# Pair-product operands built by ScalarE and VectorE copies in place of SP-queue DMAs, with the semaphores and weight-load loop that go with them

A Trainium2 kernel in raw Bass, reviewed for correctness before it was run.

## The reference

~~~python
import numpy as np
import jax
import jax.numpy as jnp
def _softmax(x, axis=-1):
    return jax.nn.softmax(x, axis=axis)
def _gelu(x):
    return jax.nn.gelu(x, approximate=True)
def _silu(x):
    return jax.nn.silu(x)
def _sigmoid(x):
    return jax.nn.sigmoid(x)
def _layernorm(x, axis=-1, eps=1e-05):
    m = jnp.mean(x, axis=axis, keepdims=True)
    v = jnp.var(x, axis=axis, keepdims=True)
    return (x - m) / jnp.sqrt(v + eps)
def _scatter_add(tgt, idx, src, axis=0):
    return tgt.at[idx].add(src)
def _segment_sum(src, seg, n):
    return jax.ops.segment_sum(src, seg, n)
kernel_name = 'mk_rec_standalone_d1_rec_r8_9939aa'
def setup_inputs(seed: int=0):
    np.random.seed(seed)
    _w = jnp.asarray
    def _rec_inputs():
        import jax
        import jax.numpy as jnp
        _rk = jax.random.key(seed)
        r_x_dense = -0.00338568 + 1.0005 * jax.random.normal(jax.random.fold_in(_rk, 1), (1024, 13), jnp.float32)
        r_x_sparse = jnp.stack([jax.random.randint(jax.random.fold_in(jax.random.fold_in(_rk, 2), 0), (1024,), 6, 49999, jnp.int32), jax.random.randint(jax.random.fold_in(jax.random.fold_in(_rk, 2), 1), (1024,), 4, 49989, jnp.int32), jax.random.randint(jax.random.fold_in(jax.random.fold_in(_rk, 2), 2), (1024,), 0, 49999, jnp.int32), jax.random.randint(jax.random.fold_in(jax.random.fold_in(_rk, 2), 3), (1024,), 0, 49991, jnp.int32), jax.random.randint(jax.random.fold_in(jax.random.fold_in(_rk, 2), 4), (1024,), 1, 49996, jnp.int32), jax.random.randint(jax.random.fold_in(jax.random.fold_in(_rk, 2), 5), (1024,), 1, 6250, jnp.int32), jax.random.randint(jax.random.fold_in(jax.random.fold_in(_rk, 2), 6), (1024,), 0, 49994, jnp.int32), jax.random.randint(jax.random.fold_in(jax.random.fold_in(_rk, 2), 7), (1024,), 6, 49999, jnp.int32), jax.random.randint(jax.random.fold_in(jax.random.fold_in(_rk, 2), 8), (1024,), 0, 6250, jnp.int32), jax.random.randint(jax.random.fold_in(jax.random.fold_in(_rk, 2), 9), (1024,), 5, 49999, jnp.int32), jax.random.randint(jax.random.fold_in(jax.random.fold_in(_rk, 2), 10), (1024,), 2, 49994, jnp.int32), jax.random.randint(jax.random.fold_in(jax.random.fold_in(_rk, 2), 11), (1024,), 5, 49997, jnp.int32), jax.random.randint(jax.random.fold_in(jax.random.fold_in(_rk, 2), 12), (1024,), 0, 49999, jnp.int32), jax.random.randint(jax.random.fold_in(jax.random.fold_in(_rk, 2), 13), (1024,), 1, 49998, jnp.int32), jax.random.randint(jax.random.fold_in(jax.random.fold_in(_rk, 2), 14), (1024,), 1, 49994, jnp.int32), jax.random.randint(jax.random.fold_in(jax.random.fold_in(_rk, 2), 15), (1024,), 2, 6250, jnp.int32), jax.random.randint(jax.random.fold_in(jax.random.fold_in(_rk, 2), 16), (1024,), 4, 49999, jnp.int32), jax.random.randint(jax.random.fold_in(jax.random.fold_in(_rk, 2), 17), (1024,), 0, 6250, jnp.int32), jax.random.randint(jax.random.fold_in(jax.random.fold_in(_rk, 2), 18), (1024,), 1, 49998, jnp.int32), jax.random.randint(jax.random.fold_in(jax.random.fold_in(_rk, 2), 19), (1024,), 1, 49998, jnp.int32), jax.random.randint(jax.random.fold_in(jax.random.fold_in(_rk, 2), 20), (1024,), 2, 49998, jnp.int32), jax.random.randint(jax.random.fold_in(jax.random.fold_in(_rk, 2), 21), (1024,), 2, 49995, jnp.int32), jax.random.randint(jax.random.fold_in(jax.random.fold_in(_rk, 2), 22), (1024,), 3, 49998, jnp.int32), jax.random.randint(jax.random.fold_in(jax.random.fold_in(_rk, 2), 23), (1024,), 2, 49997, jnp.int32), jax.random.randint(jax.random.fold_in(jax.random.fold_in(_rk, 2), 24), (1024,), 9, 6250, jnp.int32), jax.random.randint(jax.random.fold_in(jax.random.fold_in(_rk, 2), 25), (1024,), 2, 49993, jnp.int32)], axis=1)
        return (r_x_dense, r_x_sparse)
    r_x_dense, r_x_sparse = _rec_inputs()
    def _L0_rec_setup():
        import jax, jax.numpy as jnp
        import numpy as np
        N_DENSE = 13
        N_FIELDS = 26
        VOCAB = 6250
        K = 64
        BATCH = 2048
        HID = N_FIELDS * (N_FIELDS - 1) // 2 + N_FIELDS * K + N_DENSE
        key = jax.random.key(seed)
        ks = jax.random.split(key, 7)
        x_dense = jax.random.normal(ks[0], (BATCH, N_DENSE), dtype=jnp.float32)
        x_sparse = jax.random.randint(ks[1], (BATCH, N_FIELDS), 0, VOCAB)
        lim_e = np.sqrt(6.0 / (VOCAB + K))
        emb_tables = jax.random.uniform(ks[2], (N_FIELDS, VOCAB, K), minval=-lim_e, maxval=lim_e, dtype=jnp.float32)
        lim1 = np.sqrt(1.0 / HID)
        w1 = jax.random.uniform(ks[3], (HID, HID), minval=-lim1, maxval=lim1, dtype=jnp.float32)
        b1 = jax.random.uniform(ks[4], (HID,), minval=-lim1, maxval=lim1, dtype=jnp.float32)
        w2 = jax.random.uniform(ks[5], (HID, 1), minval=-lim1, maxval=lim1, dtype=jnp.float32)
        b2 = jax.random.uniform(ks[6], (1,), minval=-lim1, maxval=lim1, dtype=jnp.float32)
        return {'x_dense': x_dense, 'x_sparse': x_sparse, 'emb_tables': emb_tables, 'w1': w1, 'b1': b1, 'w2': w2, 'b2': b2}
    _L0_rec_all = _L0_rec_setup()
    _L0_rec_in = {k: v for k, v in _L0_rec_all.items() if k in ('emb_tables', 'w1', 'b1', 'w2', 'b2')}
    del _L0_rec_all
    return {'r_x_dense': r_x_dense, 'r_x_sparse': r_x_sparse, 'L0_rec_emb_tables': _L0_rec_in['emb_tables'], 'L0_rec_w1': _L0_rec_in['w1'], 'L0_rec_b1': _L0_rec_in['b1'], 'L0_rec_w2': _L0_rec_in['w2'], 'L0_rec_b2': _L0_rec_in['b2']}
def reference(r_x_dense, r_x_sparse, L0_rec_emb_tables, L0_rec_w1, L0_rec_b1, L0_rec_w2, L0_rec_b2):
    import jax
    import jax.numpy as jnp
    def _L0_rec_ref(x_dense, x_sparse, emb_tables, w1, b1, w2, b2):
        import jax, jax.numpy as jnp
        import numpy as np
        N_DENSE = 13
        N_FIELDS = 26
        VOCAB = 6250
        K = 64
        BATCH = 2048
        HID = N_FIELDS * (N_FIELDS - 1) // 2 + N_FIELDS * K + N_DENSE
        B = x_dense.shape[0]
        field_idx = jnp.arange(N_FIELDS)
        sparse_embed = emb_tables[field_idx[None, :], x_sparse]
        z = sparse_embed.reshape(B, N_FIELDS * K)
        gram = jnp.einsum('bik,bjk->bij', sparse_embed, sparse_embed)
        iu, ju = jnp.triu_indices(N_FIELDS, k=1)
        inner = gram[:, iu, ju]
        dnn_in = jnp.concatenate([x_dense, z, inner], axis=-1)
        h = jax.nn.relu(dnn_in @ w1 + b1)
        out = jax.nn.sigmoid(h @ w2 + b2)
        return out
    y = _L0_rec_ref(r_x_dense, r_x_sparse, L0_rec_emb_tables, L0_rec_w1, L0_rec_b1, L0_rec_w2, L0_rec_b2)
    return y
_drawn_inputs = setup_inputs
def setup_inputs(seed=0):
    import zlib
    import numpy as np
    out = dict(_drawn_inputs(seed))
    spreads = {}
    factors = {'r_x_dense': 5.385,
     'L0_rec_emb_tables': 8.0,
     'L0_rec_w1': 6.286,
     'L0_rec_b1': 8.0,
     'L0_rec_w2': 7.992}
    for name, (base, spread) in spreads.items():
        noise = np.random.default_rng([zlib.crc32(name.encode()), seed]).standard_normal(out[name].shape)
        drawn = base * np.exp(spread * noise) if base else spread * noise
        out[name] = jnp.asarray(drawn.astype(out[name].dtype))
    for name, factor in factors.items():
        out[name] = (out[name] * factor).astype(out[name].dtype)
    return out
~~~

## The kernel before

This version passed the check below.

~~~python
import concourse.bass as bass
from concourse import mybir
from contextlib import ExitStack
def product_interaction_mlp_kernel(nc, x_dense, x_sparse, emb, w1, b1, w2, b2, out):
    fp32 = mybir.dt.float32
    f32r = mybir.dt.float32r
    i32 = mybir.dt.int32
    ALU = mybir.AluOpType
    ACT = mybir.ActivationFunctionType
    AX = mybir.AxisListType
    P = 128
    BATCH, DENSE = x_dense.shape
    FIELDS, VOCAB, K = emb.shape
    HID = w1.shape[0]
    TILES = BATCH // P
    PAIRS = FIELDS * (FIELDS - 1) // 2
    FP = FIELDS // 2
    TAIL = PAIRS + DENSE + 1
    TT = -(-TAIL // P)
    KT = FP + TT
    LAST = TAIL - (TT - 1) * P
    HALVES = 2
    CW = [502, 500]
    HW = sum(CW)
    HSTEP = HID - HW
    BATCHES = [(0, 2), (2, 4), (6, 4), (10, FP - 10)]
    GB = 16
    GBANKS = P // GB
    RAW = 6
    SPL = 4
    LEAD = 2
    MOVES = 6
    XS = 4
    RR = FIELDS // 2
    STEPS = [([0], [0, 1]), ([1], [0, 1])]
    for t in range(2, TILES, 2):
        STEPS += [([t, t + 1], [0]), ([t, t + 1], [1])]
    TURNS = KT * len(STEPS)
    PIECES = [(n, k, h) for n, (_, halves) in enumerate(STEPS) for k in range(KT) for h in halves]
    LOADS = [3 if k == KT - 1 else 1 for _, k, _ in PIECES]
    def place(t, ts, os, g0, gn, r, x):
        for q, u in enumerate(ts):
            AFTER.setdefault(u, []).append(("T", t, q))
        for q, u in enumerate(os):
            AFTER.setdefault(u, []).append(("O", t, q))
        for q in range(GBANKS):
            AFTER.setdefault(g0 + q // gn, []).append(("G", t, q))
        AFTER.setdefault(r, []).append(("R", t, 0))
        AFTER.setdefault(x, []).append(("X", t, 0))
    AFTER = {}
    place(0, [-1, 1, 5, 9], [0, 2, 6, 9], 12, 8, 12, 12)
    place(1, [13, 14, 17, 20], [15, 16, 18, 20], 21, 2, 25, 26)
    place(2, [28, 29, 30, 31], [28, 29, 30, 32], 33, 2, 37, 38)
    place(3, [31, 33, 37, 40], [38, 39, 40, 41], 42, 4, 43, 44)
    place(4, [48, 49, 51, 53], [49, 50, 52, 54], 55, 1, 63, 64)
    place(5, [57, 59, 61, 63], [64, 65, 66, 67], 68, 2, 72, 73)
    place(6, [74, 76, 77, 78], [75, 77, 79, 80], 81, 1, 89, 90)
    place(7, [91, 92, 93, 94], [92, 93, 95, 96], 97, 1, 105, 106)
    ORDER = [e for u in sorted(AFTER) for e in AFTER[u]]
    def count(kinds, event):
        return sum(e[0] in kinds for e in ORDER[:ORDER.index(event) + 1])
    USES = [(*e, j) for e in ORDER if e[0] in "TXR" for j in range(2 if e[0] == "R" else 1)]
    def bank(event, j=0):
        return USES.index((*event, j)) % 2
    emb_rows = emb.rearrange("f v k -> (f v) k")
    def row_of(i):
        return sum(FIELDS - 1 - m for m in range(i))
    with ExitStack() as ctx:
        def sb(name, shape, dt):
            return ctx.enter_context(nc.sbuf_tensor(name, shape, dt))
        def pb(name):
            return ctx.enter_context(nc.psum_tensor(name, [P, 512], fp32))
        def sem(name):
            return ctx.enter_context(nc.semaphore(name))
        idx = sb("idx", [P, TILES, FIELDS], i32)
        wrap = sb("wrap", [P, TILES, FIELDS], i32)
        base = sb("base", [P, TILES, FIELDS], i32)
        ident = sb("ident", [P, P], fp32)
        dense = sb("dense", [P, TILES, DENSE], fp32)
        w2b = sb("w2b", [P, HALVES, HW], fp32)
        b2b = sb("b2b", [TILES, 1], fp32)
        z = sb("z", [P, FIELDS * K], fp32)
        x_hi = sb("x_hi", [P, XS, KT, P], f32r)
        x_lo = sb("x_lo", [P, XS, KT, P], f32r)
        pair_u = sb("pair_u", [P, FIELDS, P], f32r)
        pair_v = sb("pair_v", [P, FIELDS, P], f32r)
        gram = sb("gram", [FIELDS, P, FIELDS], fp32)
        square = sb("square", [P, FIELDS, FIELDS], fp32)
        tail = sb("tail", [P, TT * P], fp32)
        w_raw = sb("w_raw", [P, RAW, HW], fp32)
        w_hi = sb("w_hi", [P, SPL, HW], f32r)
        w_lo = sb("w_lo", [P, SPL, HW], f32r)
        weighed = sb("weighed", [P, 2, 512], fp32)
        parts = sb("parts", [P, TILES * 2 * HALVES], fp32)
        logits = sb("logits", [P, TILES], fp32)
        y = sb("y", [TILES, P], fp32)
        acc = [pb(f"acc{j}") for j in range(4)]
        ps_x = [pb(f"ps_x{j}") for j in range(2)]
        ps_g = [pb(f"ps_g{j}") for j in range(2)]
        idx_in = sem("idx_in")
        dense_in = sem("dense_in")
        w2_in = sem("w2_in")
        b2_in = sem("b2_in")
        w_in = [sem(f"w_in{j}") for j in range(RAW)]
        base_done = sem("base_done")
        ident_zero = sem("ident_zero")
        ident_done = sem("ident_done")
        idx_step = sem("idx_step")
        idx_done = sem("idx_done")
        w2_zero = sem("w2_zero")
        gathered = [sem(f"gathered{q}") for q in range(len(BATCHES))]
        transposed = sem("transposed")
        x_hi_done = sem("x_hi_done")
        x_lo_done = sem("x_lo_done")
        halved = sem("halved")
        moved = [sem(f"moved{q}") for q in range(len(BATCHES))]
        gram_made = sem("gram_made")
        gram_act = sem("gram_act")
        gram_dve = sem("gram_dve")
        rows_made = sem("rows_made")
        rows_done = sem("rows_done")
        tail_done = sem("tail_done")
        w_hi_done = sem("w_hi_done")
        w_lo_done = sem("w_lo_done")
        w_used = sem("w_used")
        acc_made = sem("acc_made")
        acc_read = sem("acc_read")
        sum_done = sem("sum_done")
        y_made = sem("y_made")
        y_done = sem("y_done")
        out_done = sem("out_done")
        block = ctx.enter_context(nc.Block())
        def acc_of(n, t, h, c):
            tiles, halves = STEPS[n]
            return 2 * h + c if len(tiles) == 1 else 2 * c + tiles.index(t)
        LAST_OF = {1: [3], 2: [1, 3]}
        def gram_counts(n):
            return (n + 1) // 2, n // 2
        def raw_count(m):
            return 16 * sum(LOADS[i] for i in range(m % RAW, m + 1, RAW))
        @block.sync
        def _(sp):
            sp.dma_start(idx[:], x_sparse.rearrange("(t p) f -> p t f", p=P)).then_inc(idx_in, 16)
            def load_piece(m):
                _, k, h = PIECES[m]
                cols, slot = slice(h * HSTEP, h * HSTEP + HW), m % RAW
                if m >= RAW:
                    sp.wait_ge(w_lo_done, m - RAW + 1)
                if k < KT - 1:
                    r = DENSE + P * k
                    sp.dma_start(w_raw[:, slot, :], w1[r:r + P, cols]).then_inc(w_in[slot], 16)
                else:
                    n = PAIRS - (TT - 1) * P
                    sp.dma_start(w_raw[0:n, slot, :], w1[HID - n:HID, cols]).then_inc(w_in[slot], 16)
                    sp.dma_start(w_raw[n:n + DENSE, slot, :], w1[0:DENSE, cols]).then_inc(w_in[slot], 16)
                    sp.dma_start(w_raw[n + DENSE:LAST, slot, :],
                                 b1[cols].unsqueeze(0)).then_inc(w_in[slot], 16)
            def move_operands(t, q):
                first, n = BATCHES[q]
                if q == 0 and t >= 1:
                    sp.wait_ge(gram_made, GBANKS * t)
                for par in range(2):
                    part, kt, f = slice(K * par, K * (par + 1)), slice(first, first + n), \
                        slice(2 * first + par, 2 * (first + n), 2)
                    if par == 0:
                        sp.wait_ge(x_hi_done, count("TX", ("T", t, q)))
                    for dst in (pair_u[0:K, f, :], pair_v[K:2 * K, f, :]):
                        sp.dma_start(dst.bitcast(fp32), x_hi[part, t % XS, kt, :].bitcast(fp32)).then_inc(moved[q], 16)
                    if par == 0:
                        sp.wait_ge(x_lo_done, count("TX", ("T", t, q)))
                    sp.dma_start(pair_u[K:2 * K, f, :].bitcast(fp32),
                                 x_lo[part, t % XS, kt, :].bitcast(fp32)).then_inc(moved[q], 16)
            for m in range(RAW):
                load_piece(m)
            sp.dma_start(dense[:], x_dense.rearrange("(t p) d -> p t d", p=P)).then_inc(dense_in, 16)
            sp.wait_ge(w2_zero, 1)
            for h in range(HALVES):
                o = 2 if h else 0
                sp.dma_start(w2b[:, h, o:HW],
                             w2[h * HSTEP + o:h * HSTEP + HW, :].rearrange("n o -> o n")
                             .broadcast_to([P, HW - o])).then_inc(w2_in, 16)
            sp.dma_start(b2b[:], b2.unsqueeze(0).broadcast_to([TILES, 1])).then_inc(b2_in, 16)
            m = RAW
            for u in range(-1, TURNS):
                for _ in range(LEAD if u < 0 else len(STEPS[u // KT][1])):
                    if m < len(PIECES):
                        load_piece(m)
                        m += 1
                for kind, t, q in AFTER.get(u, []):
                    if kind == "O":
                        move_operands(t, q)
            sp.wait_ge(y_done, 1)
            sp.dma_start(out.rearrange("(t p) o -> t (p o)", p=P), y[:]).then_inc(out_done, 16)
            sp.wait_ge(out_done, 16)
        @block.gpsimd
        def _(pool):
            nc.gpsimd.iota(base[:], pattern=[[0, TILES], [VOCAB, FIELDS]], base=0,
                           channel_multiplier=0).then_inc(base_done, 1)
            nc.gpsimd.memset(ident[:], 0.0).then_inc(ident_zero, 1)
            pool.wait_ge(ident_zero, 1)
            nc.gpsimd.affine_select(out=ident[:], in_=ident[:], compare_op=ALU.not_equal, fill=1.0, base=0,
                                    pattern=[[-1, P]], channel_multiplier=1).then_inc(ident_done, 1)
            pool.wait_ge(idx_done, 1)
            for t in range(TILES):
                for q, (first, n) in enumerate(BATCHES):
                    if t >= 1:
                        pool.wait_ge(transposed, count("TX", ("T", t - 1, q)))
                    for f in range(2 * first, 2 * (first + n)):
                        pool.indirect_dma_start(
                            out=z[:, K * f:K * (f + 1)], out_offset=None, in_=emb_rows,
                            in_offset=bass.IndirectOffsetOnAxis(ap=idx[:, t, f:f + 1], axis=0),
                        ).then_inc(gathered[q], 16)
        @block.tensor
        def _(pe):
            def bank_free(event, j=0):
                u = USES.index((*event, j))
                if u >= 2:
                    kind, t, q, i = USES[u - 2]
                    if kind == "R":
                        pe.wait_ge(rows_done, 2 * count("R", (kind, t, q)) - 1 + i)
                    else:
                        pe.wait_ge(x_lo_done, count("TX", (kind, t, q)))
            def transpose_z(t, q):
                first, n = BATCHES[q]
                pe.wait_ge(gathered[q], 16 * 2 * n * (t + 1))
                bank_free(("T", t, q))
                for j in range(n):
                    last = nc.tensor.transpose(ps_x[bank(("T", t, q))][:, P * j:P * (j + 1)],
                                               z[:, P * (first + j):P * (first + j + 1)], ident[:])
                last.then_inc(transposed, 1)
            def pair_products(t, q):
                if q == 0:
                    pe.wait_ge(halved, len(BATCHES) * (t + 1))
                    for landed in moved:
                        pe.wait_ge(landed, 16 * MOVES * (t + 1))
                n = GBANKS * t + q
                if n >= 2:
                    pe.wait_ge(*((gram_dve, gram_counts(n - 1)[1]) if n % 2 else
                                 (gram_act, gram_counts(n - 1)[0])))
                for g in range(GB):
                    s = GB * q + g
                    last = nc.tensor.matmul(ps_g[q % 2][0:FIELDS, g * FIELDS:(g + 1) * FIELDS],
                                            pair_u[:, :, s], pair_v[:, :, s], start=True, stop=True)
                last.then_inc(gram_made, 1)
            def product_rows(t):
                pe.wait_ge(gram_act, gram_counts(GBANKS * (t + 1))[0])
                pe.wait_ge(gram_dve, gram_counts(GBANKS * (t + 1))[1])
                for j in range(2):
                    bank_free(("R", t, 0), j)
                    for i in range(RR):
                        last = nc.tensor.transpose(
                            ps_x[bank(("R", t, 0), j)][:, FIELDS * i:FIELDS * (i + 1)],
                            gram[:, :, RR * j + i], ident[0:FIELDS, 0:FIELDS])
                    last.then_inc(rows_made, 1)
            def transpose_tail(t):
                pe.wait_ge(tail_done, t + 1)
                bank_free(("X", t, 0))
                for j in range(TT):
                    last = nc.tensor.transpose(ps_x[bank(("X", t, 0))][:, P * j:P * (j + 1)],
                                               tail[:, P * j:P * (j + 1)], ident[:])
                last.then_inc(transposed, 1)
            def multiply(m):
                n, k, h = PIECES[m]
                tiles, halves = STEPS[n]
                slot = m % SPL
                rows = LAST if k == KT - 1 else P
                for q, (first, _) in enumerate(BATCHES):
                    if k == first:
                        pe.wait_ge(x_lo_done, count("TX", ("T", tiles[-1], q)))
                if k == FP:
                    pe.wait_ge(x_lo_done, count("TX", ("X", tiles[-1], 0)))
                pe.wait_ge(w_hi_done, m + 1)
                pe.wait_ge(w_lo_done, m + 1)
                for c, w in enumerate(CW):
                    cols = slice(sum(CW[:c]), sum(CW[:c]) + w)
                    for t in tiles:
                        j = acc_of(n, t, h, c)
                        if k == 0 and n >= 1:
                            pe.wait_ge(acc_read, len(acc) * (n - 1) + j + 1)
                        o = acc[j][:, 0:w]
                        hi, lo = x_hi[0:rows, t % XS, k, :], x_lo[0:rows, t % XS, k, :]
                        nc.tensor.matmul(o, hi, w_hi[0:rows, slot, cols], start=k == 0, stop=False)
                        nc.tensor.matmul(o, hi, w_lo[0:rows, slot, cols], start=False, stop=False)
                        last = nc.tensor.matmul(o, lo, w_hi[0:rows, slot, cols], start=False,
                                                stop=k == KT - 1)
                        if k == KT - 1 and j not in LAST_OF[len(halves)]:
                            last.then_inc(acc_made, 1)
                last.then_inc(w_used, 1)
            PARTS = {"T": transpose_z, "G": pair_products, "R": lambda t, _: product_rows(t),
                     "X": lambda t, _: transpose_tail(t), "O": lambda t, q: None}
            pe.wait_ge(ident_done, 1)
            m = 0
            for u in range(-1, TURNS):
                if u >= 0:
                    for _ in STEPS[u // KT][1]:
                        multiply(m)
                        m += 1
                for kind, t, q in AFTER.get(u, []):
                    PARTS[kind](t, q)
            pe.wait_ge(sum_done, 1)
            nc.tensor.transpose(ps_x[0][0:TILES, 0:P], logits[:], ident[:]).then_inc(y_made, 1)
        @block.scalar
        def _(act):
            def split_piece(m):
                slot = m % SPL
                rows = LAST if PIECES[m][1] == KT - 1 else P
                act.wait_ge(w_in[m % RAW], raw_count(m))
                if m >= SPL:
                    act.wait_ge(w_used, m - SPL + 1)
                nc.scalar.copy(w_hi[0:rows, slot, :], w_raw[0:rows, m % RAW, :]).then_inc(w_hi_done, 1)
            def high_z(t, q):
                first, n = BATCHES[q]
                act.wait_ge(transposed, count("TX", ("T", t, q)))
                nc.scalar.copy(x_hi[:, t % XS, first:first + n, :].rearrange("p k b -> p (k b)"),
                               ps_x[bank(("T", t, q))][:, 0:n * P]).then_inc(x_hi_done, 1)
            def pair_operands(t, q):
                first, n = BATCHES[q]
                if q == 0 and t >= 1:
                    act.wait_ge(gram_made, GBANKS * t)
                act.wait_ge(x_hi_done, count("TX", ("T", t, q)))
                for par in range(2):
                    last = nc.scalar.mul(pair_v[0:K, 2 * first + par:2 * (first + n):2, :],
                                         x_hi[K * par:K * (par + 1), t % XS, first:first + n, :].bitcast(fp32),
                                         0.5)
                last.then_inc(halved, 1)
            def read_pairs(t, q):
                if q % 2 == 0:
                    act.wait_ge(gram_made, GBANKS * t + q + 1)
                    nc.scalar.copy(gram[:, GB * q:GB * (q + 1), :].rearrange("i b j -> i (b j)"),
                                   ps_g[q % 2][0:FIELDS, 0:GB * FIELDS]).then_inc(gram_act, 1)
            def read_rows(t):
                for j in range(2):
                    act.wait_ge(rows_made, 2 * t + j + 1)
                    nc.scalar.copy(square[:, RR * j:RR * (j + 1), :].rearrange("p i j -> p (i j)"),
                                   ps_x[bank(("R", t, 0), j)][:, 0:RR * FIELDS]).then_inc(rows_done, 1)
            def high_tail(t):
                act.wait_ge(transposed, count("TX", ("X", t, 0)))
                nc.scalar.copy(x_hi[:, t % XS, FP:KT, :].rearrange("p k b -> p (k b)"),
                               ps_x[bank(("X", t, 0))][:, 0:TT * P]).then_inc(x_hi_done, 1)
            PARTS = {"T": high_z, "O": pair_operands, "G": read_pairs, "R": lambda t, _: read_rows(t),
                     "X": lambda t, _: high_tail(t)}
            m = 0
            for u in range(-1, TURNS):
                ahead = LEAD if u < 0 else len(STEPS[u // KT][1])
                for _ in range(min(ahead, len(PIECES) - m)):
                    split_piece(m)
                    m += 1
                for kind, t, q in AFTER.get(u, []):
                    PARTS[kind](t, q)
            act.wait_ge(b2_in, 16)
            act.wait_ge(y_made, 1)
            nc.scalar.activation(y[:], ps_x[0][0:TILES, 0:P], ACT.Sigmoid, bias=b2b[:]).then_inc(y_done, 1)
        @block.vector
        def _(dve):
            dve.wait_ge(idx_in, 16)
            nc.vector.tensor_scalar(wrap[:], idx[:], 0, VOCAB, ALU.is_lt, ALU.mult).then_inc(idx_step, 1)
            dve.wait_ge(idx_step, 1)
            nc.vector.tensor_tensor(idx[:], idx[:], wrap[:], ALU.add).then_inc(idx_step, 1)
            dve.wait_ge(idx_step, 2)
            nc.vector.tensor_scalar(idx[:], idx[:], VOCAB - 1, 0, ALU.min, ALU.max).then_inc(idx_step, 1)
            dve.wait_ge(idx_step, 3)
            dve.wait_ge(base_done, 1)
            nc.vector.tensor_tensor(idx[:], idx[:], base[:], ALU.add).then_inc(idx_done, 1)
            nc.vector.memset(tail[:, TAIL:TT * P], 0.0)
            nc.vector.memset(tail[:, TAIL - 1:TAIL], 1.0)
            nc.vector.memset(w2b[:, 1, 0:2], 0.0).then_inc(w2_zero, 1)
            def split_piece(m):
                slot = m % SPL
                rows = LAST if PIECES[m][1] == KT - 1 else P
                dve.wait_ge(w_hi_done, m + 1)
                nc.vector.tensor_tensor(w_lo[0:rows, slot, :], w_raw[0:rows, m % RAW, :],
                                        w_hi[0:rows, slot, :], ALU.subtract).then_inc(w_lo_done, 1)
            def low_z(t, q):
                first, n = BATCHES[q]
                flat = "p k b -> p (k b)"
                dve.wait_ge(x_hi_done, count("TX", ("T", t, q)))
                nc.vector.tensor_tensor(x_lo[:, t % XS, first:first + n, :].rearrange(flat),
                                        ps_x[bank(("T", t, q))][:, 0:n * P],
                                        x_hi[:, t % XS, first:first + n, :].rearrange(flat),
                                        ALU.subtract).then_inc(x_lo_done, 1)
            def read_pairs(t, q):
                if q % 2 == 1:
                    dve.wait_ge(gram_made, GBANKS * t + q + 1)
                    nc.vector.tensor_copy(gram[:, GB * q:GB * (q + 1), :].rearrange("i b j -> i (b j)"),
                                          ps_g[q % 2][0:FIELDS, 0:GB * FIELDS]).then_inc(gram_dve, 1)
            def make_tail(t):
                if t == 0:
                    dve.wait_ge(dense_in, 16)
                dve.wait_ge(rows_done, 2 * t + 1)
                nc.vector.tensor_copy(tail[:, PAIRS:PAIRS + DENSE], dense[:, t, :])
                dve.wait_ge(rows_done, 2 * t + 2)
                for i in range(FIELDS - 1):
                    last = nc.vector.tensor_tensor(tail[:, row_of(i):row_of(i + 1)],
                                                   square[:, i, i + 1:FIELDS],
                                                   square[:, i + 1:FIELDS, i], ALU.add)
                last.then_inc(tail_done, 1)
            def low_tail(t):
                flat = "p k b -> p (k b)"
                dve.wait_ge(x_hi_done, count("TX", ("X", t, 0)))
                nc.vector.tensor_tensor(x_lo[:, t % XS, FP:KT, :].rearrange(flat),
                                        ps_x[bank(("X", t, 0))][:, 0:TT * P],
                                        x_hi[:, t % XS, FP:KT, :].rearrange(flat),
                                        ALU.subtract).then_inc(x_lo_done, 1)
            def second_layer(n):
                tiles, halves = STEPS[n]
                if n == 0:
                    dve.wait_ge(w2_in, 32)
                banks = sorted((acc_of(n, t, h, c), t, h, c)
                               for t in tiles for h in halves for c in range(len(CW)))
                for j, t, h, c in banks:
                    if j in LAST_OF[len(halves)]:
                        dve.wait_ge(w_used, PIECES.index((n, KT - 1, h)) + 1)
                    else:
                        before = sum(4 - len(LAST_OF[len(x)]) for _, x in STEPS[:n])
                        dve.wait_ge(acc_made, before + sum(b not in LAST_OF[len(halves)]
                                                           for b in range(j + 1)))
                    if len(acc) * n + j >= 2:
                        dve.wait_ge(acc_read, len(acc) * n + j - 1)
                    w, at = CW[c], sum(CW[:c])
                    nc.vector.scalar_tensor_tensor(
                        out=weighed[:, j % 2, 0:w], in0=acc[j][:, 0:w], scalar=0.0,
                        in1=w2b[:, h, at:at + w], op0=ALU.max, op1=ALU.mult,
                        accum_out=parts[:, 4 * t + 2 * h + c:4 * t + 2 * h + c + 1]).then_inc(acc_read, 1)
            PARTS = {"T": low_z, "O": lambda t, q: None, "G": read_pairs, "R": lambda t, _: make_tail(t),
                     "X": lambda t, _: low_tail(t)}
            m = 0
            for u in range(-1, TURNS):
                ahead = LEAD if u < 0 else len(STEPS[u // KT][1])
                for _ in range(min(ahead, len(PIECES) - m)):
                    split_piece(m)
                    m += 1
                if u % KT == KT - 1 and u > 0:
                    second_layer(u // KT)
                for kind, t, q in AFTER.get(u, []):
                    PARTS[kind](t, q)
            dve.wait_ge(acc_read, len(acc) * len(STEPS))
            nc.vector.tensor_reduce(out=logits[:], in_=parts[:].rearrange("p (t c) -> p t c", c=4),
                                    axis=AX.X, op=ALU.add).then_inc(sum_done, 1)
_INS = ['r_x_dense', 'r_x_sparse', 'L0_rec_emb_tables', 'L0_rec_w1', 'L0_rec_b1', 'L0_rec_w2', 'L0_rec_b2']
_OUTS = [((1024, 1), 'float32')]
def kernel(**inputs):
    import numpy as _np
    import concourse.bacc as _bacc
    from concourse import mybir as _mybir
    from concourse.bass_utils import run_bass_kernel_spmd as _run
    nc = _bacc.Bacc("TRN2", target_bir_lowering=False, num_devices=1)
    arrays, args = {}, []
    for name in _INS:
        a = _np.ascontiguousarray(inputs[name])
        arrays[f"in_{name}_dram"] = a
        args.append(nc.dram_tensor(f"in_{name}_dram", a.shape, _mybir.dt.from_np(a.dtype), kind="ExternalInput").ap())
    for i, (shape, dtype) in enumerate(_OUTS):
        dt = _mybir.dt.from_np(_np.dtype(dtype))
        args.append(nc.dram_tensor(f"out_{i}_dram", shape, dt, kind="ExternalOutput").ap())
    product_interaction_mlp_kernel(nc, *args)
    r = _run(nc, [arrays], core_ids=[0])
    return r.results[0]["out_0_dram"]
~~~

## The change

The operands of the per-sample Gram products, `pair_u` = [hi; lo] and `pair_v` = [hi/2; hi], were assembled by six small SBUF-to-SBUF DMAs per batch plus two ScalarE multiplies. This version builds them on the compute engines: ScalarE fills partitions 0–63 of both buffers and VectorE fills partitions 64–127, each shifting the field's half of `x_hi` or `x_lo` to the target partitions. Two counters, `pairs_act` and `pairs_dve`, replace `halved` and the four `moved` semaphores. The SP queue's loop is left with the weight stream alone, so its loads follow in one plain loop.

~~~diff
--- before.py
+++ after.py
@@ -28,9 +28,8 @@
     GBANKS = P // GB
     RAW = 6
     SPL = 4
     LEAD = 2
-    MOVES = 6
     XS = 4
     RR = FIELDS // 2
     STEPS = [([0], [0, 1]), ([1], [0, 1])]
     for t in range(2, TILES, 2):
@@ -111,10 +110,10 @@
         gathered = [sem(f"gathered{q}") for q in range(len(BATCHES))]
         transposed = sem("transposed")
         x_hi_done = sem("x_hi_done")
         x_lo_done = sem("x_lo_done")
-        halved = sem("halved")
-        moved = [sem(f"moved{q}") for q in range(len(BATCHES))]
+        pairs_act = sem("pairs_act")
+        pairs_dve = sem("pairs_dve")
         gram_made = sem("gram_made")
         gram_act = sem("gram_act")
         gram_dve = sem("gram_dve")
         rows_made = sem("rows_made")
@@ -154,23 +153,8 @@
                     sp.dma_start(w_raw[0:n, slot, :], w1[HID - n:HID, cols]).then_inc(w_in[slot], 16)
                     sp.dma_start(w_raw[n:n + DENSE, slot, :], w1[0:DENSE, cols]).then_inc(w_in[slot], 16)
                     sp.dma_start(w_raw[n + DENSE:LAST, slot, :],
                                  b1[cols].unsqueeze(0)).then_inc(w_in[slot], 16)
-            def move_operands(t, q):
-                first, n = BATCHES[q]
-                if q == 0 and t >= 1:
-                    sp.wait_ge(gram_made, GBANKS * t)
-                for par in range(2):
-                    part, kt, f = slice(K * par, K * (par + 1)), slice(first, first + n), \
-                        slice(2 * first + par, 2 * (first + n), 2)
-                    if par == 0:
-                        sp.wait_ge(x_hi_done, count("TX", ("T", t, q)))
-                    for dst in (pair_u[0:K, f, :], pair_v[K:2 * K, f, :]):
-                        sp.dma_start(dst.bitcast(fp32), x_hi[part, t % XS, kt, :].bitcast(fp32)).then_inc(moved[q], 16)
-                    if par == 0:
-                        sp.wait_ge(x_lo_done, count("TX", ("T", t, q)))
-                    sp.dma_start(pair_u[K:2 * K, f, :].bitcast(fp32),
-                                 x_lo[part, t % XS, kt, :].bitcast(fp32)).then_inc(moved[q], 16)
             for m in range(RAW):
                 load_piece(m)
             sp.dma_start(dense[:], x_dense.rearrange("(t p) d -> p t d", p=P)).then_inc(dense_in, 16)
             sp.wait_ge(w2_zero, 1)
@@ -179,17 +163,10 @@
                 sp.dma_start(w2b[:, h, o:HW],
                              w2[h * HSTEP + o:h * HSTEP + HW, :].rearrange("n o -> o n")
                              .broadcast_to([P, HW - o])).then_inc(w2_in, 16)
             sp.dma_start(b2b[:], b2.unsqueeze(0).broadcast_to([TILES, 1])).then_inc(b2_in, 16)
-            m = RAW
-            for u in range(-1, TURNS):
-                for _ in range(LEAD if u < 0 else len(STEPS[u // KT][1])):
-                    if m < len(PIECES):
-                        load_piece(m)
-                        m += 1
-                for kind, t, q in AFTER.get(u, []):
-                    if kind == "O":
-                        move_operands(t, q)
+            for m in range(RAW, len(PIECES)):
+                load_piece(m)
             sp.wait_ge(y_done, 1)
             sp.dma_start(out.rearrange("(t p) o -> t (p o)", p=P), y[:]).then_inc(out_done, 16)
             sp.wait_ge(out_done, 16)
         @block.gpsimd
@@ -229,11 +206,10 @@
                                                z[:, P * (first + j):P * (first + j + 1)], ident[:])
                 last.then_inc(transposed, 1)
             def pair_products(t, q):
                 if q == 0:
-                    pe.wait_ge(halved, len(BATCHES) * (t + 1))
-                    for landed in moved:
-                        pe.wait_ge(landed, 16 * MOVES * (t + 1))
+                    pe.wait_ge(pairs_act, len(BATCHES) * (t + 1))
+                    pe.wait_ge(pairs_dve, len(BATCHES) * (t + 1))
                 n = GBANKS * t + q
                 if n >= 2:
                     pe.wait_ge(*((gram_dve, gram_counts(n - 1)[1]) if n % 2 else
                                  (gram_act, gram_counts(n - 1)[0])))
@@ -318,12 +294,13 @@
                 if q == 0 and t >= 1:
                     act.wait_ge(gram_made, GBANKS * t)
                 act.wait_ge(x_hi_done, count("TX", ("T", t, q)))
                 for par in range(2):
-                    last = nc.scalar.mul(pair_v[0:K, 2 * first + par:2 * (first + n):2, :],
-                                         x_hi[K * par:K * (par + 1), t % XS, first:first + n, :].bitcast(fp32),
-                                         0.5)
-                last.then_inc(halved, 1)
+                    f = slice(2 * first + par, 2 * (first + n), 2)
+                    high = x_hi[K * par:K * (par + 1), t % XS, first:first + n, :].bitcast(fp32)
+                    nc.scalar.mul(pair_v[0:K, f, :], high, 0.5)
+                    last = nc.scalar.copy(pair_u[0:K, f, :], high)
+                last.then_inc(pairs_act, 1)
             def read_pairs(t, q):
                 if q % 2 == 0:
                     act.wait_ge(gram_made, GBANKS * t + q + 1)
                     nc.scalar.copy(gram[:, GB * q:GB * (q + 1), :].rearrange("i b j -> i (b j)"),
@@ -377,8 +354,19 @@
                 nc.vector.tensor_tensor(x_lo[:, t % XS, first:first + n, :].rearrange(flat),
                                         ps_x[bank(("T", t, q))][:, 0:n * P],
                                         x_hi[:, t % XS, first:first + n, :].rearrange(flat),
                                         ALU.subtract).then_inc(x_lo_done, 1)
+            def pair_operands(t, q):
+                first, n = BATCHES[q]
+                if q == 0 and t >= 1:
+                    dve.wait_ge(gram_made, GBANKS * t)
+                dve.wait_ge(x_lo_done, count("TX", ("T", t, q)))
+                for par in range(2):
+                    f = slice(2 * first + par, 2 * (first + n), 2)
+                    part = slice(K * par, K * (par + 1))
+                    nc.vector.tensor_copy(pair_u[K:2 * K, f, :], x_lo[part, t % XS, first:first + n, :])
+                    last = nc.vector.tensor_copy(pair_v[K:2 * K, f, :], x_hi[part, t % XS, first:first + n, :])
+                last.then_inc(pairs_dve, 1)
             def read_pairs(t, q):
                 if q % 2 == 1:
                     dve.wait_ge(gram_made, GBANKS * t + q + 1)
                     nc.vector.tensor_copy(gram[:, GB * q:GB * (q + 1), :].rearrange("i b j -> i (b j)"),
@@ -420,9 +408,9 @@
                     nc.vector.scalar_tensor_tensor(
                         out=weighed[:, j % 2, 0:w], in0=acc[j][:, 0:w], scalar=0.0,
                         in1=w2b[:, h, at:at + w], op0=ALU.max, op1=ALU.mult,
                         accum_out=parts[:, 4 * t + 2 * h + c:4 * t + 2 * h + c + 1]).then_inc(acc_read, 1)
-            PARTS = {"T": low_z, "O": lambda t, q: None, "G": read_pairs, "R": lambda t, _: make_tail(t),
+            PARTS = {"T": low_z, "O": pair_operands, "G": read_pairs, "R": lambda t, _: make_tail(t),
                      "X": lambda t, _: low_tail(t)}
             m = 0
             for u in range(-1, TURNS):
                 ahead = LEAD if u < 0 else len(STEPS[u // KT][1])
~~~

## The check

The check is the build for the chip, then a run in the instruction-level simulator with its race detector on. The run must end, and the outputs must be finite and agree with the reference within bounds. The ways it can end:

A. it passes
B. a data race: two accesses to the same memory (SBUF, PSUM or DRAM) that nothing orders, a PSUM bank conflict among them
C. a semaphore race: a wait that different increments can meet, or an increment or clear that is not ordered with a wait and can change what the wait sees
D. deadlock or hang: instructions wait on each other for ever, whether the build finds the cycle, the simulator stops, or the run times out
E. NaN or inf turns up in an output or on the way
F. wrong values: finite, but they differ from the reference by more than the check allows
G. a read of memory that was never written or still holds another tile's data, or an access out of bounds
H. the build refuses the kernel: no space, an operand or instruction that the hardware rules do not allow, or a check of the builder such as low-precision accumulation
I. the chip stops the program with an error

## The review, before the run

**Constants.** PAIRS = 325, TAIL = 339, TT = 3, FP = 13, KT = 16, so there are 8 steps, 128 turns and 160 weight pieces. BATCHES is [(0,2),(2,4),(6,4),(10,3)].

**`pair_u`/`pair_v` writers against PE reads.** ScalarE writes only partitions 0–63 and VectorE only 64–127, so the writers never overlap. Each adds 1 per (t, q) on its last copy, giving 4(t+1) after tile t. PE waits for exactly `len(BATCHES) * (t + 1)` on both counters before G(t,0). Putting the increment on the last of several in-order instructions is the pattern `halved` and `tail_done` already used.

**Reuse of the single pair buffer.** Both engines run `wait_ge(gram_made, GBANKS * t)` at q == 0, and the later q follow in program order. `gram_made` cannot run past 8t, because G(t,0) needs the new operands. This also orders each engine's writes for t+1 after its own for t.

**Deadlock.** VectorE gains the `gram_made` wait, so O(t,0) must lie after the last G(t-1).
- The O(t,0) turns for t = 1..7 are 15, 28, 38, 49, 64, 75, 92.
- The last G(t-1) turns are 12, 24, 36, 43, 62, 71, 88. All are earlier.
- G(t,0) must follow O(t,3): 9<12, 20<21, 32<33, 41<42, 54<55, 67<68, 80<81, 96<97.
- Where T and O share a turn (9, 20, 28–30, 40, 49, 77, 92, 93), `place` appends T first.
- VectorE runs `second_layer` before the events of turns 15, 31 and so on. It waits on multiplies of that same turn, which PE issues before its own events.

No wait points forward.

**`x_lo` read after write on VectorE.** `low_z` and the copy are on one engine, where program order alone is not enough. The Trainium skill's VectorE page says the drain does not make such a read safe. `dve.wait_ge(x_lo_done, count("TX", ("T", t, q)))` closes this, with the count `low_z` itself produces. `x_hi` is covered by the `x_hi_done` wait in the same `low_z`. ScalarE keeps its own `x_hi_done` wait.

**`x_hi` slot reuse (XS = 4).** VectorE now reads `x_hi[t]`, which ScalarE overwrites in `high_z(t+4)`. The chain is `pairs_dve`, PE's wait at G(t,0), the later PE transpose of t+4, `transposed`, then ScalarE. It holds for every t. `x_lo[t]` is overwritten by VectorE only after that same chain.

**SP queue.** `load_piece` still waits `w_lo_done >= m - RAW + 1`, and w_lo follows w_hi, so both readers of a `w_raw` slot are done. At most one piece per `w_in` slot is in flight, so `raw_count` stays exact. Removing the moves removes waits from SP and adds none. No reference to `MOVES`, `halved` or `moved` remains.

**Shapes.** `slice(2*first+par, 2*(first+n), 2)` has n entries for par 0 and 1. Both sides are [64, n, 128].

**Operand rules.** Starts are partitions 0 or 64 with 64 rows. ScalarE already moved 64–127 to 0–63 in the old multiply. A VectorE copy has one SBUF input, and the VectorE instructions here that have two SBUF inputs start both at partition 0, so the two-input quadrant hazard does not arise.

**Dtypes.** ScalarE copies a float32 view into f32r, as before. VectorE copies f32r to f32r; its `tensor_tensor` already takes f32r inputs and writes f32r. The values are already rounded, so a second rounding should change nothing.

**Numerics.** The Gram is hi·hi/2 + lo·hi. Adding its transpose in `make_tail` gives hi·hi + lo·hi + hi·lo, the same contents as before. Every element of the pair buffers is written for each tile before PE reads it.

**Least trusted place.** The VectorE `pair_operands` deserves the least trust: partition-shifting f32r copies are new on this engine, and so is its `gram_made` wait. The event table and existing operand use close both as far as the code shows.

Chances: A 91%, B 3%, C 1%, D 1%, E 0.5%, F 1%, G 0.5%, H 1.5%, I 0.5%.

Forecast: A.

## The result

The version passed the check.

## Why

The version before the change passed, so what needs explaining is the new producers of `pair_u` and `pair_v`, their counters, and the freed SP loop.

**Operands ready before PE reads.** ScalarE fills partitions 0–63 of both buffers and VectorE fills 64–127, so the writers never overlap. Each raises its counter once per (t, q). Before the first group of tile t, PE runs `pe.wait_ge(pairs_act, len(BATCHES) * (t + 1))` and the same on `pairs_dve`. The total after tile t is exactly 4(t+1). Waiting on `pairs_act` alone would have left VectorE's last copies of some tiles unordered against the matmuls, a race (not run): for tile 1, O(1,3) stands at turn 20, after VectorE's last weight split that PE has waited for by G(1,0) at turn 21.

**Single buffer used again.** Both engines hold `wait_ge(gram_made, GBANKS * t)` at q == 0. `gram_made` reaches 8t only after the last group of tile t-1. VectorE's own `read_pairs(t-1, 7)` already waits for the same count at the last G(t-1) turn, before O(t,0), so in this event order the new VectorE wait repeats an order that holds without it.

**The same wait and deadlock.** The wait is safe because O(t,0) follows the last G(t-1) in every tile: 15, 28, 38, 49, 64, 75, 92 against 12, 24, 36, 43, 62, 71, 88. Suppose O(1,0) stood at turn 11. In ScalarE and VectorE code it would then come before their `read_pairs` at turn 12, and would wait for `gram_made` 8. PE's third group at turn 12 waits for `gram_act` 1, which ScalarE's later `read_pairs` gives. PE would stop after two groups and all three would wait for ever (not run).

PE must also reach those groups. VectorE and ScalarE split weights two pieces ahead of PE's multiplies, so the splits for every turn up to 12 precede a wait at turn 15. ScalarE's `w_used` waits refer only to pieces of earlier turns.

**VectorE reading its own output.** `low_z` writes `x_lo` and `pair_operands` reads it on the same engine. The Trainium skill's VectorE page says the drain alone does not make this safe. `dve.wait_ge(x_lo_done, count("TX", ("T", t, q)))` orders it, because that is the count `low_z(t, q)` itself brings about. `x_hi` is covered by the `x_hi_done` wait in `low_z`.

**`x_hi` and `x_lo` slots.** Tile t+4 overwrites the slot of tile t. VectorE's copies raise `pairs_dve`, PE waits for it at G(t,0), PE later transposes tile t+4, and ScalarE waits for `transposed`. G(0..3, 0) stand at turns 12, 21, 33, 42 and T(4..7, 0) at 48, 57, 74, 91.

**SP loop.** `load_piece` keeps `sp.wait_ge(w_lo_done, m - RAW + 1)`, so each `w_in` slot holds one piece in flight and `raw_count` stays exact.

**Numbers.** Each slice names n fields for par 0 and for par 1. The buffers hold [hi; lo] and [hi/2; hi] as before. Swapping VectorE's `part` between the parities would have put the wrong fields into the lo·hi term, a finite error of the size of that correction (not run); nothing printed shows whether the bounds would catch it.

The evidence does not isolate whether a second f32r write leaves an already rounded value bit-identical. The pass shows only that the outputs stay within bounds. Nothing printed shows whether the change is faster.

## On a chip

The pass does not show that a chip moves f32r values between partitions 64–127 and 0–63 on ScalarE and VectorE bit for bit; the ScalarE shift was in the earlier version, but no chip run is shown. The Trainium skill's SBUF page says VectorE in a two-port mode locks GpSimd out of the shared port, so the new VectorE copies may delay the `indirect_dma_start` gathers; that is a question of time, and it was not measured here.

## The review in hindsight

The forecast was right. What decided it was listing the turn of each O(t,0) beside the last G(t-1), because the new `gram_made` wait on VectorE could have closed a cycle had it stood earlier; PE's new wait on `pairs_dve` could have done so too, and the review's check that G(t,0) follows O(t,3) covers that. The second decisive step was matching the `x_lo_done` count to the one `low_z` produces, instead of trusting program order on one engine.

One step was thinner than its conclusion. "No wait points forward" was drawn from the event turns and the order within a turn, without showing that PE can reach those groups while VectorE waits. The weight splits allow it: with `LEAD = 2` and the split loop at the head of each turn, VectorE's code stands two pieces ahead of PE's multiplies until the pieces run out. A shorter argument was also there: `read_pairs(t-1, 7)` makes VectorE wait for the same count at an earlier turn, as it did in the version that passed, so the new wait is already met when VectorE comes to it.

The remark that a second f32r rounding "should change nothing" was also an assumption. The pass fits it but does not test it alone.

## What to carry to other kernels

When DMAs are replaced by compute-engine copies, the engine that takes over the work also takes over the wait for buffer reuse. Write down where that wait stands in the engine's own order, and check that everything the awaited engine still needs from it comes earlier. If the copy reads what the same engine just wrote, look for a semaphore wait on that result: program order alone is not enough. Follow each newly read source buffer to its next overwrite as well.
